# A change to a kernel

A Trainium2 kernel in raw Bass. Each change is traced through the code before it is run; then its result is given, and at the end why.

## The inputs

From the reference program:

~~~python
kernel_name = 'mk_gnn_resnorm_d2_gnn_r64_9135b1'
~~~

The reference program's inputs, by name, type and shape:

~~~text
x: float32 [50000, 128]
src: int32 [12500]
dst: int32 [12500]
edge_type_8: int32 [12500]
L0_gnn_W_emb: float32 [128, 128]
L0_gnn_b_emb: float32 [128]
L0_gnn_bases: float32 [2, 4, 128, 128]
L0_gnn_w_coe: float32 [2, 8, 4]
L0_gnn_self_loop: float32 [2, 128, 128]
L0_gnn_bn_gamma: float32 [2, 128]
L0_gnn_bn_beta: float32 [2, 128]
L0_gnn_bn_mean: float32 [2, 128]
L0_gnn_bn_var: float32 [2, 128]
L1_gnn_comp: float32 [8, 20]
L1_gnn_basis: float32 [20, 128, 128]
L1_gnn_root: float32 [128, 128]
L1_gnn_bias1: float32 [128]
L1_gnn_gat_w: float32 [128, 128]
L1_gnn_att_src: float32 [4, 32]
L1_gnn_att_dst: float32 [4, 32]
L1_gnn_gat_bias: float32 [128]
~~~

## The kernel

This version passes the check below. Parts that the changes do not touch are left out, as marked.

~~~python
import concourse.bass as bass
from concourse import mybir
from contextlib import ExitStack
from itertools import islice
def gnn_program(nc, x, src, dst, etype, W_emb, b_emb, bases, w_coe, self_loop, bn_gamma, bn_beta,
                bn_mean, bn_var, comp, basis, root, bias1, gat_w, att_src, att_dst, gat_bias, out):
    f32, bf16, i32, u8 = mybir.dt.float32, mybir.dt.bfloat16, mybir.dt.int32, mybir.dt.uint8
    ALU, ACT, AX = mybir.AluOpType, mybir.ActivationFunctionType, mybir.AxisListType
    P = 128
    N, D = x.shape
    E = src.shape[0]
    R = comp.shape[0]
# ... lines 13 to 24 left out
    GRP = [[(t, min(4, T - t)) for t in range(0, T, 4)]] * 4
    NG = [len(g) for g in GRP]
    FIRST = [sum(NG[:l]) for l in range(5)]
# ... lines 28 to 30 left out
    SUB = 3
    NSUB = NT // SUB
    assert NSUB * SUB == NT
    SW = SUB * D
    REST = N - NT * P
    RING = 4
    XRING = 3
    DENSE_STEPS = range(-2, NSUB + 5)
    OFF_B0 = 0
    OFF_B1 = OFF_B0 + D
    OFF_B2 = OFF_B1 + D
    BRW = OFF_B2 + D
    ctx = ExitStack()
    with ctx:
        def sb(name, shape, dt=f32):
            return ctx.enter_context(nc.sbuf_tensor(name, shape, dt))
        def sem(name):
            return ctx.enter_context(nc.semaphore(name))
# ... lines 49 to 61 left out
        sm_d = dram("sm_d", (N, 1), i32)
# ... lines 63 to 70 left out
        G = sb("G", [P, T * D])
        g3 = G[:, :].rearrange("p (t f) -> p t f", f=D)
# ... lines 73 to 77 left out
        XT, XDT, SUM, HT, (HM, ST) = ([EW[:, (2 * i + k) * 512:(2 * i + k + 1) * 512] for k in range(2)] for i in range(5))
        XS = (HM, ST)
        OT = [CBM[:, k * 512:(k + 1) * 512] for k in range(4)]
        XB = [sb(f"XB{k}", [P, SW]) for k in range(XRING)]
        Z = [sb(f"Z{k}", [P, SW]) for k in range(RING)]
# ... lines 83 to 90 stand in the diff
        V = [sb("V0", [P, B * D]), sb("V1", [P, B * D]), sb("V2", [P, R * D])]
# ... lines 92 to 97 stand in the diff
        TYP = [sb(f"TYP{k}", [P, 512], u8) for k in range(2)]
        KC = sb("KC", [P, D + 1])
# ... lines 100 to 102 left out
        src_i = sb("src_i", [P, T], i32)
        lead_i = sb("lead_i", [P, T], i32)
        slot_i = sb("slot_i", [P, T], i32)
# ... lines 106 to 122 left out
        (Wemb, rt, gbb, attb, wcb, slf, sc, vt, wT, wbc, BR, BRV, Cm, IM, tmp, FBC, fld, bs, bn4) = places(
            CBM, P, [D, D, D, 2 * D, 2 * R * B, 2 * D, 2 * D, 2 * D, 2 * D, 2 * P, BRW, B * D, P, D, D, 2 * T, 2 * T, 2 * B * D, 8 * D])
# ... lines 125 to 152 left out
            CBM[:, 2 * T * H:], T, [H * P] * 6 + [H * T] * 4 + [T] * 2 + [P] * 2 + [H] * 2 + [2 * H] * 2 + [T])
        EA, ESR = places(xT3, P, [T * H] * 2)
        AS, = places(V[2], P, [T * H])
        DG, CX, PN, PF, CM = (DG0, DG1), (CX0, CX1), (PN0, PN1), (PF0, PF1), (CM0, CM1)
        BK = [ctx.enter_context(nc.psum_tensor(f"BK{k}", [P, 512], f32)) for k in range(8)]
        edge_tiles_set, edges_loaded, weights_loaded = sem("edge_tiles_set"), sem("edges_loaded"), sem("weights_loaded")
        ident_ready, edge_prep, edge_columns, carry_masks = (sem(n) for n in ("ident_ready", "edge_prep", "edge_columns", "carry_masks"))
        indices_ready, index_consts, table_filled = (sem(n) for n in ("indices_ready", "index_consts", "table_filled"))
        flags_ready, flags_stored, flags_loaded = (sem(n) for n in ("flags_ready", "flags_stored", "flags_loaded"))
        places_zeroed, count_ends, counts_carried = (sem(n) for n in ("places_zeroed", "count_ends", "counts_carried"))
        coefs_ready, coefs_stored, coefs1_ready, coefs1_stored = (sem(n) for n in ("coefs_ready", "coefs_stored", "coefs1_ready", "coefs1_stored"))
        parts_ready, bias_parts, bias_parts_stored = sem("parts_ready"), sem("bias_parts"), sem("bias_parts_stored")
        weight_products, act_weights, dve_weights = (sem(n) for n in ("weight_products", "act_weights", "dve_weights"))
        dense_weights, dense_products, bias_ready = (sem(n) for n in ("dense_weights", "dense_products", "bias_ready"))
        blocks_zeroed, bases_loaded, bases_combined, parts_taken, parts_stored, parts_moved, relation_done = (
            sem(n) for n in ("blocks_zeroed", "bases_loaded", "bases_combined", "parts_taken", "parts_stored", "parts_moved", "relation_done"))
        pool_tick, dve_order = sem("pool_tick"), sem("dve_order")
        slots_set, slots_found = sem("slots_set"), sem("slots_found")
        gathered = [sem(f"gathered{k}") for k in range(8)]
        x_loaded = [sem(f"x_loaded{k}") for k in range(XRING)]
        out_stored = [sem(f"out_stored{k}") for k in range(RING)]
        x_transposed, xT_copied, h1_made, hT_ready, h2_made = (sem(n) for n in ("x_transposed", "xT_copied", "h1_made", "hT_ready", "h2_made"))
        p_ready, p_squared, q_made, z_ready, z_squared, out_ready = (sem(n) for n in ("p_ready", "p_squared", "q_made", "z_ready", "z_squared", "out_ready"))
        y_mean2, y_variance, y_deviation, y_scale = (sem(n) for n in ("y_mean2", "y_variance", "y_deviation", "y_scale"))
        z_variance, z_deviation, z_scale = (sem(n) for n in ("z_variance", "z_deviation", "z_scale"))
        src_transposed, srcT_ready, dst_transposed, dstT_ready = (sem(n) for n in ("src_transposed", "srcT_ready", "dst_transposed", "dstT_ready"))
        coefs_loaded = [sem(f"coefs_loaded{k}") for k in range(3)]
        types_loaded = [sem(f"types_loaded{k}") for k in range(2)]
        typed_rows, half_used, scores_taken, scores_summed = (sem(n) for n in ("typed_rows", "half_used", "scores_taken", "scores_summed"))
        coefs_applied, products_made, sums_ready, nodesT_ready = (sem(n) for n in ("coefs_applied", "products_made", "sums_ready", "nodesT_ready"))
        rows_made, rows_taken, back_made, back_taken, masked = (sem(n) for n in ("rows_made", "rows_taken", "back_made", "back_taken", "masked"))
        bias_rows = [sem(f"bias_rows{k}") for k in range(2)]
        nodesT_stored = sem("nodesT_stored")
        nodesT_loaded = [sem(f"nodesT_loaded{k}") for k in range(2)]
        x_kept = [sem(f"x_kept{k}") for k in range(4)]
        x_back = [sem(f"x_back{k}") for k in range(2)]
        table_stored = sem("table_stored")
        y_stored = sem("y_stored")
        stats_ready, deviations_ready, shift_ready, rows_normal = (sem(n) for n in ("stats_ready", "deviations_ready", "shift_ready", "rows_normal"))
        attention_pe, attention_act, attention_dve = (sem(n) for n in ("attention_pe", "attention_act", "attention_dve"))
        node_parts, node_ends, edges_weighted = (sem(n) for n in ("node_parts", "node_ends", "edges_weighted"))
        weighted, weightedT, sums_back, finals_loaded = sem("weighted"), sem("weightedT"), sem("sums_back"), [sem(f"finals_loaded{k}") for k in range(2)]
        final_stats, final_deviations, final_shift, final_rows = (sem(n) for n in ("final_stats", "final_deviations", "final_shift", "final_rows"))
        scattered = [sem(f"scattered{k}") for k in range(4)]
        def schedule():
            ks = iter(DENSE_STEPS)
# ... lines 199 to 209 left out
            rest = list(ks)
# ... lines 211 to 214 left out
        DENSE = {0: lambda s: 3 if s < 12 else 1, "relations": 0, "between": (0, 13, 2), 1: lambda s: 1 + int(s % 3 == 0), 2: lambda s: 0}
        ITEMS = schedule()
        def first_products(s):
            ks = [k for kind, l, i, steps in ITEMS for k in steps if (l, i) <= (2, s) and kind != "scores"]
            return min(ks[-1] + 2, NSUB + 1)
# ... lines 220 to 225 stand in the diff
        def group(l, g):
            t0, w = GRP[l][g]
            return FIRST[l] + g, t0, w, w * P
# ... lines 229 to 234 left out
        BATCHES = ([(kind, g) for g in range(NG[0]) for kind in ("x", "node")]
# ... lines 236 to 238 left out
        for i, (kind, g) in enumerate(BATCHES):
# ... lines 240 to 242 left out
        def landed(eng, kind, g):
            s, _, after = GATHER[kind, g]
            eng.wait_ge(s, after)
        def bc_mid(a, n):
            return a.unsqueeze(1).broadcast_to([a.shape[0], n, a.shape[1]])
        def bc_in(a, n):
            return a.unsqueeze(2).broadcast_to([a.shape[0], a.shape[1], n])
        def cut(a, f):
            return a.rearrange("p (b f) -> p b f", f=f)
# ... lines 252 to 271 left out
        def _(sp):
# ... lines 273 to 287 left out
            def dense(k):
                if (a := sub(k, 1)) and a[0] + XRING <= NSUB:
                    q, _, _ = a
                    sp.wait_ge(x_transposed, q + 1)
                    load_x(q + XRING)
                if (a := sub(k, -4)):
                    q, y, _ = a
                    sp.wait_ge(out_ready, q + 1)
                    if q == NSUB:
                        sp.dma_start(out[NT * P:N, :], Z[y][P - REST:P, 0:D]).then_inc(out_stored[y], 16)
# ... lines 298 to 333 left out
            def load_coefficients(l, g):
                n, t0, w, c = group(l, g)
                buf, done, _ = ring_of(n)
                sp.dma_start(cut(buf[:, 0:B * c], c), bcast(cb_d[l][:, t0 * P:t0 * P + c])).then_inc(done, 16)
            def load_types(g):
# ... lines 339 to 342 left out
                else:
                    sp.wait_ge(products_made, FIRST[2])
                sp.dma_start(TYP[k][:, 0:c], bcast(ty_d[0, t0 * P:t0 * P + c])).then_inc(types_loaded[k], 16)
                sp.dma_start(CI[k][:, 0:c], bcast(ci_d[0, t0 * P:t0 * P + c])).then_inc(types_loaded[k], 16)
            def next_coefficients(l, s):
                for g in ((0, 1) if l == 0 and s == -1 else (s + 2,)):
                    n = FIRST[l] + g
                    if n < FIRST[2] and (s >= 0 or l == 0) and s < NG[l]:
                        if n >= 3:
                            sp.wait_ge(products_made, n - 2)
# ... lines 353 to 355 left out
            def before(l, s):
# ... lines 357 to 366 left out
                if l == 0:
                    if s >= 1:
                        sp.wait_ge(products_made, n - 1)
# ... lines 370 to 372 left out
                    sp.dma_start(xs_d[t0 * P:t0 * P + c, :].rearrange("(t p) f -> p t f", p=P),
                                 g3[:, t0:t0 + w, :]).then_inc(x_kept[(s + 1) % 4], 16)
                if l == 1:
                    sp.wait_ge(products_made, n - 1)
# ... lines 377 to 383 left out
                    if s >= 1:
                        sp.wait_ge(rows_taken, n - 1)
                    sp.dma_start(cut(XS[k][:, 0:c], D), xs_d[t0 * P:t0 * P + c, :].rearrange("(t p) f -> p t f", p=P)
                                 ).then_inc(x_back[k], 16)
            def after(l, s):
                if l == 0 and 0 <= s - 1 < NG[l]:
                    n, t0, w, c = group(l, s - 1)
                    sp.wait_ge(masked, n + 1)
                    sp.dma_start(hT_d[:, t0 * P:t0 * P + c], HM[:, 0:c]).then_inc(nodesT_stored, 16)
                if l != 1 and 0 <= s - 1 < NG[l]:
                    n, t0, w, c = group(l, s - 1)
                    sp.wait_ge(back_taken, n + 1)
                    tab = h_d if l == 0 else l_d
                    sp.dma_start(tab[t0 * P:t0 * P + c, :].rearrange("(t p) f -> p t f", p=P),
                                 cut(ST[:, 0:c], D)).then_inc(table_stored, 16)
                if l == 1 and 0 <= s - 2 < NG[l]:
                    n, t0, w, c = group(l, s - 2)
                    sp.wait_ge(rows_normal, s)
                    sp.dma_start(y_d[t0 * P:t0 * P + c, :].rearrange("(t p) f -> p t f", p=P),
                                 xd3[:, t0:t0 + w, :]).then_inc(y_stored, 16)
            for kind, l, s, steps in ITEMS:
                if kind == "relations":
                    sp.wait_ge(coefs1_ready, 1)
# ... lines 407 to 415 stand in the diff
                n, t0, w, c = group(3, g)
                if g >= 2:
                    sp.wait_ge(weighted, g - 1)
                sp.dma_start(cut(XDT[g % 2][:, 0:c], D), l_d[t0 * P:t0 * P + c, :].rearrange("(t p) f -> p t f", p=P)
                             ).then_inc(finals_loaded[g % 2], 16)
        @block.gpsimd
        def _(g_):
# ... lines 423 to 429 left out
            g_.memset(ones3[:, :], 1.0).then_inc(pool_tick, 1)
# ... lines 431 to 438 left out
            g_.dma_start(sm_d[0:NT * P, :].rearrange("(p j) o -> p (j o)", p=P), big_i[:, 0:NT]).then_inc(table_filled, 16)
# ... lines 440 to 446 left out
            node_bound = g_.to_reg(N - 1)
            slot_bound = g_.to_reg(EP - 1)
            g_.wait_ge(indices_ready, 1)
            def gather(kind, g, table, idx, to, bound):
                s, before, _ = GATHER[kind, g]
                if before:
                    g_.wait_ge(s, before)
                for t in range(GRP[LAYER[kind]][g][0], sum(GRP[LAYER[kind]][g])):
                    g_.indirect_dma_start(
                        out=to[:, t, :], out_offset=None, in_=table,
                        in_offset=bass.IndirectOffsetOnAxis(ap=idx[:, t:t + 1], axis=0),
                        bounds_check=bound, oob_is_err=False).then_inc(s, 16)
# ... lines 459 to 465 left out
            for t in range(T):
                g_.indirect_dma_start(
                    out=sm_d, out_offset=bass.IndirectOffsetOnAxis(ap=lead_i[:, t:t + 1], axis=0),
                    in_=iota_i[:, t:t + 1], in_offset=None,
                    bounds_check=node_bound, oob_is_err=False).then_inc(slots_set, 16)
            g_.wait_ge(slots_set, T * 16)
            g_.wait_ge(flags_stored, 32)
            g_.wait_ge(relation_done, 3)
            for g in range(HALF - 3, NG[0]):
                first_gathers(g)
            def look_up(t):
                g_.indirect_dma_start(
# ... lines 478 to 484 stand in the diff
            g_.wait_ge(rows_taken, FIRST[1])
            g_.wait_ge(table_stored, NG[0] * 16)
            for g in range(NG[1]):
                if g >= EARLY:
                    g_.wait_ge(slots_found, sum(GRP[1][g]) * 16)
                gather("h", g, h_d, slot_i, g3, slot_bound)
                if EARLY + g < NG[1]:
                    t0, w = GRP[1][EARLY + g]
                    for t in range(t0, t0 + w):
                        look_up(t)
            g_.wait_ge(rows_normal, NG[1] + 1)
            g_.wait_ge(y_stored, NG[1] * 16)
            for g in range(NG[2]):
                gather("y", g, y_d, slot_i, g3, slot_bound)
            g_.wait_ge(rows_taken, FIRST[3])
            g_.wait_ge(table_stored, (NG[0] + NG[2]) * 16)
            for g in range(NG[2]):
                gather("l", g, l_d, slot_i, g3, slot_bound)
            for y in range(RING):
                g_.wait_ge(out_stored[y], len(range(y, NSUB + 1, RING)) * 16)
            for g in range(NG[3]):
                n, t0, w, c = group(3, g)
                g_.wait_ge(final_rows, g + 1)
                for t in range(w):
                    g_.indirect_dma_start(
                        out=out, out_offset=bass.IndirectOffsetOnAxis(ap=lead_i[:, t0 + t:t0 + t + 1], axis=0),
                        in_=OT[g % 4][:, t * D:(t + 1) * D], in_offset=None,
                        bounds_check=node_bound, oob_is_err=False).then_inc(scattered[g % 4], 16)
            for k in range(4):
                g_.wait_ge(scattered[k], sum(GRP[3][g][1] for g in range(k, NG[3], 4)) * 16)
        @block.tensor
        def _(pe):
# ... lines 517 to 546 left out
            nc.tensor.transpose(BK[4][:, 0:D], BR[:, OFF_B0:OFF_B0 + D], ident[:, :])
            nc.tensor.transpose(BK[4][:, D:2 * D], BR[:, OFF_B1:OFF_B1 + D], ident[:, :])
            nc.tensor.transpose(BK[4][:, 2 * D:3 * D], BR[:, OFF_B2:OFF_B2 + D], ident[:, :]).then_inc(weight_products, 1)
# ... lines 550 to 552 left out
            nc.tensor.matmul(BK[6][:, 0:1], M[0][:, :], b1p[:, :], start=True, stop=True).then_inc(dense_products, 1)
            pe.wait_ge(bias_ready, (3 + 3) * 16)
            pe.wait_ge(dense_weights, 7)
            def dense(k):
# ... lines 557 to 571 stand in the diff
                    q, y, n = a
                    pe.wait_ge(x_loaded[q % XRING], q // XRING * 16 + 16)
# ... lines 574 to 578 left out
                if (a := sub(k, 1)):
# ... lines 580 to 585 left out
                    nc.tensor.matmul(BK[5][:, 0:n * D], M[0][:, :], xT[q % 3][:, 0:n * D], start=True, stop=True).then_inc(h1_made, 1)
                if (a := sub(k, 0)):
# ... lines 588 to 591 left out
                    nc.tensor.matmul(BK[6][:, 0:n * D], M[1][:, :], hT[q % 2][:, 0:n * D], start=True, stop=True).then_inc(h2_made, 1)
            def transposes(l, g):
# ... lines 594 to 599 stand in the diff
                if l == 1:
                    return
# ... lines 602 to 607 left out
                if n >= 3:
                    pe.wait_ge(back_taken, FIRST[l] + max(g - 2, 0))
# ... lines 610 to 612 left out
            def messages(l, g):
# ... lines 614 to 632 left out
                else:
                    cb = cut(ring_of(n)[0][:, 0:B * c], c)
                    pe.wait_ge(coefs_applied, n + 1)
                    for b in range(B):
                        last = nc.tensor.matmul(u, V[l][:, b * D:(b + 1) * D], cb[:, b, :], start=False, stop=(b == B - 1))
                last.then_inc(products_made, 1)
# ... lines 639 to 650 stand in the diff
                pe.wait_ge(nodesT_ready, n + 1)
                pe.wait_ge(back_taken, n)
                if l != 1:
                    pe.wait_ge(dstT_ready, dst_count(l, min(g + 2, NG[l] - 1)) + 1)
                for t in range(w):
                    last = nc.tensor.transpose(BK[1][:, t * P:(t + 1) * P], HT[n % 2][:, t * P:(t + 1) * P], ident[:, :])
                if l == 2:
                    pe.wait_ge(hT_ready, first_products(g + 1))
                    for t in range(w):
                        o = SW + 2 * H * t
                        last = nc.tensor.matmul(BK[5][:, o:o + 2 * H], HT[n % 2][:, t * P:(t + 1) * P], A8[:, :],
                                                start=True, stop=True)
                last.then_inc(back_made, 1)
            for kind, l, s, steps in ITEMS:
                if kind == "relations":
                    pe.wait_ge(parts_moved, PART * 16)
# ... lines 667 to 678 stand in the diff
                    last.then_inc(weight_products, 1)
                    pe.wait_ge(relation_done, 2)
                if kind == "step":
                    if s + 1 < NG[l]:
# ... lines 683 to 688 stand in the diff
                    pe.wait_ge(attention_dve, 1)
                    pe.wait_ge(back_taken, FIRST[3])
# ... lines 691 to 695 left out
                    nc.tensor.transpose(BK[3][0:T, P + T:P + 2 * T], mk_out[:, :], ident[0:T, 0:T]).then_inc(node_parts, 1)
                if kind == "scores" and s == 4:
# ... lines 698 to 706 stand in the diff
            pe.wait_ge(scores_summed, NG[2])
            pe.wait_ge(attention_dve, 2)
# ... lines 709 to 747 left out
        def _(act):
# ... lines 749 to 752 left out
            for j in range(PART):
                act.dma_start(CB[j * R:(j + 1) * R, j * NB:(j + 1) * NB], comp).then_inc(bases_loaded, 16)
                act.dma_start(cut(BT[j * NB:(j + 1) * NB, :], D), basis[:, j * IP:(j + 1) * IP, :]).then_inc(bases_loaded, 16)
# ... lines 756 to 762 stand in the diff
                    q, y, n = a
                    act.wait_ge(y_variance, q + 1)
                    if q >= 2:
                        act.wait_ge(y_scale, q - 1)
                    nc.scalar.activation(sd1[q % 2][:, 0:n], var1[q % 2][:, 0:n], ACT.Sqrt, bias=eps[:, 0:1]).then_inc(y_deviation, 1)
                if (a := sub(k, -1)):
                    q, y, n = a
                    act.wait_ge(p_ready, q + 1)
                    nc.scalar.activation(p2[q % 2][:, 0:n * D], pT[q % 3][:, 0:n * D], ACT.Square).then_inc(p_squared, 1)
# ... lines 772 to 777 left out
                if (a := sub(k, 1)):
# ... lines 779 to 782 left out
                    nc.scalar.activation(hT[q % 2][:, 0:n * D], BK[5][:, 0:n * D], ACT.Relu, bias=b0c[:, 0:1]).then_inc(hT_ready, 1)
                if (a := sub(k, -3)):
                    q, y, n = a
                    act.wait_ge(z_variance, q + 1)
                    if q >= 2:
                        act.wait_ge(z_scale, q - 1)
                    nc.scalar.activation(sd2[q % 2][:, 0:n], zv[q % 2][:, 0:n], ACT.Sqrt, bias=eps[:, 0:1]).then_inc(z_deviation, 1)
                if (a := sub(k, -4)):
                    q, y, n = a
                    act.wait_ge(z_scale, q + 1)
# ... lines 793 to 795 left out
                    last.then_inc(out_ready, 1)
                if (a := sub(k, -2)):
                    q, y, n = a
                    act.wait_ge(z_ready, q + 1)
                    if q >= 2:
                        act.wait_ge(z_variance, q - 1)
                    nc.scalar.activation(z2[q % 2][:, 0:n * D], Z[y][:, 0:n * D], ACT.Square, scale=D ** -0.5).then_inc(z_squared, 1)
# ... lines 803 to 813 left out
            def transposed(l, g):
                n, t0, w, c = group(l, g)
                act.wait_ge(src_transposed, n + 1)
                nc.scalar.copy(XT[n % 2][:, 0:c], BK[0][:, 0:c]).then_inc(srcT_ready, 1)
# ... lines 818 to 820 left out
            def nodes(l, g):
                n, t0, w, c = group(l, g)
                act.wait_ge(sums_ready, n + 1)
                if n >= 2:
                    act.wait_ge(back_made, n - 1)
                    act.wait_ge(masked, min(n - 1, NG[0]))
                nc.scalar.activation(HT[n % 2][:, 0:c], SUM[n % 2][:, 0:c], ACT.Identity if l == 2 else ACT.Relu,
                                     bias=(b0e, b1p, b2c)[l][:, 0:1]).then_inc(nodesT_ready, 1)
            def take_rows(l, g):
                n, t0, w, c = group(l, g)
# ... lines 831 to 838 stand in the diff
                if dst_count(l, g):
                    act.wait_ge(table_stored, dst_count(l, g) * 16)
                if l == 2:
                    nc.scalar.copy(ADS.rearrange("p (h t) -> p t h", t=T)[:, t0:t0 + w, :],
                                   cut(BK[5][:, SW:SW + 2 * H * w], 2 * H)).then_inc(scores_taken, 1)
                nc.scalar.copy(ST[:, 0:c], BK[1][:, 0:c]).then_inc(back_taken, 1)
            def batch(j):
                lo = 0 if j < NG[1] else 4
                hi = 4 + GRP[1][j - 1][1] if j else GRP[1][j][1]
# ... lines 848 to 864 left out
            for kind, l, s, steps in ITEMS:
                if kind == "relations":
# ... lines 867 to 873 left out
                    nc.scalar.activation(XD[:, LATE * D:LATE_END * D], ident[:, 0:1].broadcast_to([P, (LATE_END - LATE) * D]),
                                         ACT.Copy, scale=0.0).then_inc(relation_done, 1)
                if kind == "step":
                    if s + 1 < NG[l]:
# ... lines 878 to 893 stand in the diff
            nc.scalar.activation(AL, AL, ACT.Exp)
            nc.scalar.activation(SF, SF, ACT.Exp).then_inc(attention_act, 1)
# ... lines 896 to 898 left out
            for g in range(0, NG[3] + 1):
                if g >= 1:
                    j, (_, w) = g - 1, GRP[3][g - 1]
                    i = j % 2 * 4
                    act.wait_ge(final_shift, g)
                    if j >= 4:
                        act.wait_ge(scattered[j % 4], sum(GRP[3][k][1] for k in range(j % 4, j, 4)) * 16)
# ... lines 906 to 915 left out
        def _(v):
# ... lines 917 to 931 left out
            nc.vector.scalar_tensor_tensor(out=lead, in0=fnx, scalar=float(BIG), in1=ef[:, 0:P],
                                           op0=ALU.mult, op1=ALU.add).then_inc(edge_prep, 1)
# ... lines 934 to 954 left out
            nc.vector.tensor_copy(ufl[:, R:2 * R], cut(F, P)[:, :, P - 1]).then_inc(count_ends, 1)
# ... lines 956 to 1006 left out
            nc.vector.tensor_tensor(cut(BRV, D), cut(BK[3][:, :], D), bc_mid(sc[:, 0:D], B), ALU.mult)
            nc.vector.tensor_tensor(M[0][:, :], BK[2][:, 0:D], sc[:, 0:D], ALU.mult)
            nc.vector.tensor_copy(M[2][:, :], BK[2][:, 2 * D:3 * D])
            nc.vector.tensor_tensor(BR[:, OFF_B0:OFF_B0 + D], BK[2][:, D:2 * D], sc[:, 0:D], ALU.mult)
            nc.vector.tensor_copy(BR[:, OFF_B1:OFF_B1 + D], vt[:, D:2 * D])
            nc.vector.tensor_tensor(attb[:, 0:D], attS[:, :], attb[:, D:2 * D], ALU.add)
            link(nc.vector.tensor_tensor(BR[:, OFF_B2:OFF_B2 + D], BK[2][:, 3 * D:4 * D], gbb, ALU.add))
            link(nc.vector.tensor_tensor(BR[:, OFF_B0:OFF_B0 + D], BR[:, OFF_B0:OFF_B0 + D], vt[:, 0:D], ALU.add))
            for a, m, to in ((ident[:, :], 0, A8[:, 0:H]), (ident[:, :], 1, A8[:, H:2 * H]), (gbb, 0, C8[:, 0:H]), (gbb, 0, C8[:, H:2 * H])):
                link(nc.vector.tensor_tensor(tmp, a, attb[:, m * D:(m + 1) * D], ALU.mult))
# ... lines 1017 to 1022 stand in the diff
            split(BRH, BRV[0:1, :], rest_b, bias_parts)
            link(nc.vector.tensor_copy(B3h[:, 0:BRW], BR[0:1, :]))
            nc.vector.tensor_tensor(bsp, BR[0:1, :], B3h[:, 0:BRW], ALU.subtract).then_inc(dve_weights, 2)
# ... lines 1026 to 1038 left out
            link(nc.vector.tensor_reduce(mean1[:, 1:2], BK[5][:, 0:D], AX.X, ALU.add))
            link(nc.vector.tensor_scalar(mean1[:, 1:2], mean1[:, 1:2], 1.0 / D, None, ALU.mult))
            nc.vector.memset(KC[:, D:D + 1], 1.0 / D)
            nc.vector.tensor_scalar(KC[:, 0:D], BK[5][:, 0:D], mean1[:, 1:2], None, ALU.subtract).then_inc(dense_weights, 1)
            v.wait_ge(dense_products, 2)
            nc.vector.tensor_tensor(b0c[:, :], b0e[:, :], BK[6][:, 0:1], ALU.subtract).then_inc(dense_weights, 1)
            def dense(k):
                a, b, c = sub(k, 0), sub(k, -2), sub(k, -3)
# ... lines 1047 to 1053 stand in the diff
                    v.wait_ge(z_squared, q + 1)
                    if q >= 2:
                        v.wait_ge(z_deviation, q - 1)
                    nc.vector.tensor_reduce(zv[q % 2][:, 0:n], cut(z2[q % 2][:, 0:n * D], D), AX.X, ALU.add).then_inc(z_variance, 1)
                if b:
                    q, y, n = b
                    v.wait_ge(y_deviation, q + 1)
                    nc.vector.reciprocal(rs1[q % 2][:, 0:n], sd1[q % 2][:, 0:n]).then_inc(y_scale, 1)
                if b:
                    q, y, n = b
                    v.wait_ge(y_scale, q + 1)
# ... lines 1065 to 1079 stand in the diff
                    if q >= 3:
# ... lines 1081 to 1086 stand in the diff
                cb = cut(buf[:, 0:B * c], c)
                v.wait_ge(done, value)
                v.wait_ge(srcT_ready, n + 1)
                nc.vector.tensor_tensor(cb, cb, bc_mid(XT[n % 2][:, 0:c], B), ALU.mult).then_inc(coefs_applied, 1)
            def rows_by_type(g):
                n, t0, w, c = group(2, g)
                v.wait_ge(types_loaded[g % 2], (g // 2 + 1) * 32)
                v.wait_ge(srcT_ready, n + 1)
                if g:
                    v.wait_ge(typed_rows, R * g)
                link(nc.vector.tensor_tensor(HM[:, 0:c], XT[n % 2][:, 0:c], CI[g % 2][:, 0:c], ALU.mult))
                for r in range(R):
                    q = g * 2 + r // B
                    if q < 3:
                        v.wait_ge(products_made, FIRST[2])
                    elif r % B == 0:
                        if q % 2:
                            v.wait_ge(half_used, (q - 3) // 2 + 1)
                        else:
# ... lines 1106 to 1111 stand in the diff
                if g >= 2:
                    v.wait_ge(scores_summed, g - 1)
                link(nc.vector.tensor_tensor(cut(XT[g % 2][:, 0:c], D), g3[:, t0:t0 + w, :], bc_mid(attS[:, :], w), ALU.mult))
                nc.vector.tensor_reduce(AS.rearrange("p (h t) -> p t h", t=T)[:, t0:t0 + w, :],
                                        XT[g % 2][:, 0:c].rearrange("p (t h d) -> p t h d", h=H, d=HD), AX.X, ALU.add).then_inc(scores_summed, 1)
            def segment_sums(l, g, source):
                n, t0, w, c = group(l, g)
                first = 0.0
                if g:
                    v.wait_ge(sums_ready, n)
# ... lines 1122 to 1127 stand in the diff
                if g:
                    v.wait_ge(nodesT_stored, g * 16)
                nc.vector.scalar_tensor_tensor(out=HM[:, 0:c], in0=FLG[:, t0 * P + 1:t0 * P + 1 + c], scalar=0.0,
                                               in1=HT[n % 2][:, 0:c], op0=ALU.is_equal, op1=ALU.mult).then_inc(masked, 1)
            def shift(j):
                lo, hi = (0 if j < NG[1] else 4), (4 + GRP[1][j - 1][1] if j else GRP[1][j][1])
# ... lines 1134 to 1136 left out
                link(nc.vector.reciprocal(rs[:, lo:hi], sd[:, lo:hi]))
# ... lines 1138 to 1142 left out
            def residual_rows(j):
                tiles_ = []
                if j < NG[1]:
                    n, t0, w, c = group(1, j)
                    v.wait_ge(rows_made, n + 1)
                    v.wait_ge(x_back[j % 2], (j // 2 + 1) * 16)
                    nc.vector.scalar_tensor_tensor(out=g3[:, t0:t0 + w, :], in0=cut(BK[3][:, 0:c], D), scalar=0.0,
                                                   in1=cut(XS[j % 2][:, 0:c], D), op0=ALU.max, op1=ALU.add).then_inc(rows_taken, 1)
                    tiles_ += [(g3[:, t0 + t, :], t) for t in range(w)]
                if j:
                    n, t0, w, c = group(1, j - 1)
                    v.wait_ge(back_made, n + 1)
                    nc.vector.tensor_tensor(xd3[:, t0:t0 + w, :], cut(BK[1][:, 0:c], D), xd3[:, t0:t0 + w, :], ALU.add).then_inc(back_taken, 1)
                    tiles_ += [(xd3[:, t0 + t, :], 4 + t) for t in range(w)]
                if j < NG[1]:
                    v.wait_ge(rows_taken, FIRST[1] + j + 1)
                if j:
                    v.wait_ge(back_taken, FIRST[1] + j)
# ... lines 1161 to 1168 left out
            def node_scores(part):
                own_score, node_score = VAL[:, H * T:2 * H * T], VAL[:, 0:H * T]
                if part == 0:
                    v.wait_ge(back_taken, FIRST[3])
# ... lines 1173 to 1175 left out
                    nc.vector.tensor_tensor(hT3(VAL), hT3(VAL), bc_mid(repm[:, :], 2 * H), ALU.mult).then_inc(attention_dve, 1)
# ... lines 1177 to 1181 left out
                elif part == 1:
# ... lines 1183 to 1192 left out
                    nc.vector.tensor_copy(CE[:, H:2 * H], cut(SF, P)[:, :, 0]).then_inc(node_ends, 1)
                else:
                    v.wait_ge(node_parts, 2)
                    link(nc.vector.tensor_copy(CO, BK[2][0:T, 0:2 * H]))
                    for k, a in enumerate((BA, SF)):
                        for h in range(H):
                            o = a[:, h * P:(h + 1) * P]
                            last = nc.vector.scalar_tensor_tensor(out=o, in0=lf[:, :], scalar=CO[:, k * H + h:k * H + h + 1], in1=o,
                                                                  op0=ALU.mult, op1=ALU.add)
                    link(last)
                    link(nc.vector.scalar_tensor_tensor(out=cut(BA, P), in0=bc_mid(own[:, :], H), scalar=NEG, in1=cut(BA, P),
                                                        op0=ALU.mult, op1=ALU.add))
                    v.sem_inc(attention_dve, 1)
            v.wait_ge(flags_loaded, 16)
            for kind, l, s, steps in ITEMS:
                if kind == "step":
                    if l == 0 and 0 <= s < 4:
                        edge_coefficients(TM, OHU, wcb1[:, :], 2 * s)
# ... lines 1211 to 1233 stand in the diff
                    residual_rows(s)
                if kind == "scores" and s:
                    if s == 1:
                        v.wait_ge(rows_made, FIRST[3])
                        v.wait_ge(products_made, FIRST[3])
# ... lines 1239 to 1267 left out
            nc.vector.tensor_copy(CE[:, 0:H], cut(FM, P)[:, :, P - 1]).then_inc(attention_dve, 1)
# ... lines 1269 to 1282 left out
            nc.vector.tensor_copy(CE[:, 0:H], cut(BM, P)[:, :, 0]).then_inc(attention_dve, 1)
# ... lines 1284 to 1347 left out
~~~

## The check

Each version is built for the chip and then run in the instruction-level simulator with its race detector on. The run must end, and the outputs must be finite and agree with the reference within bounds. A version can fail by a data race, a semaphore race, a deadlock, NaN or inf, wrong values, a read of memory that it has not written, or a refusal by the build. The simulator fills memory that was never written with NaN and refuses most reads of bytes that still belong to an earlier tile.

## Change 1, to the kernel above

~~~diff
--- before.py
+++ after.py
@@ -83,8 +83,9 @@
         xT3, pT3 = sb("xT3", [P, 3 * SW]), sb("pT3", [P, 3 * SW])
         xT, pT = ([a[:, k * SW:(k + 1) * SW] for k in range(3)] for a in (xT3, pT3))
         hT, p2, z2 = ([sb(f"{n}{k}", [P, SW]) for k in range(2)] for n in ("hT", "p2_", "z2_"))
-        m2, var1, sd1, rs1, zv, sd2, rs2 = ([sb(f"{n}_{k}", [P, SUB]) for k in range(2)]
-                                            for n in ("m2", "var1", "sd1", "rs1", "zv", "sd2", "rs2"))
+        small = sb("small", [P, 14 * SUB])
+        m2, var1, sd1, rs1, zv, sd2, rs2 = ([small[:, (2 * i + k) * SUB:(2 * i + k + 1) * SUB] for k in range(2)]
+                                            for i in range(7))
         ident = sb("ident", [P, P])
         ones3 = sb("ones3", [3, P], bf16)
         eps = sb("eps", [P, 1])
@@ -92,6 +93,7 @@
         M = [sb(f"M{l}", [P, D]) for l in range(3)]
         BVH = sb("BVH", [8 * B, D], bf16)
         A8 = sb("A8", [P, 2 * H])
+        B2R = sb("B2R", [P, D])
         C8 = sb("C8", [P, 2 * H])
         attS = sb("attS", [P, D])
         gw = sb("gw", [P, D])
@@ -220,6 +222,10 @@
         def scored(k):
             l, s = next((l, s) for kind, l, s, steps in ITEMS if k in steps)
             return 0 if l < 2 else min(max(s - 1, 0), NG[2]) if l == 2 else NG[2]
+        TURNS = {k - 2 for kind, l, i, steps in ITEMS for k in steps if l == 0 or (kind, l) == ("between", 1)}
+        OTHER_BANK = [q for q in sorted(TURNS) if q >= 0 and q % 2]
+        def norm_bank(q):
+            return BK[3] if q in OTHER_BANK else BK[7]
         def sub(k, o):
             q = k + o
             return (q, q % RING, SUB if q < NSUB else 1) if 0 <= q <= NSUB else None
@@ -407,9 +413,11 @@
                     sp.dma_start(cb_d[1].rearrange("b (t e) -> t b e", e=P), cut(TM, P)).then_inc(coefs1_stored, 16)
                 if kind == "step":
                     before(l, s)
+                if kind == "step" and l == 0:
+                    after(l, s)
                 for k in steps:
                     dense(k)
-                if kind == "step":
+                if kind == "step" and l:
                     after(l, s)
             sp.wait_ge(table_stored, (NG[0] + NG[2]) * 16)
             for g in range(NG[3]):
@@ -478,7 +486,7 @@
                     out=slot_i[:, t:t + 1], out_offset=None, in_=sm_d,
                     in_offset=bass.IndirectOffsetOnAxis(ap=src_i[:, t:t + 1], axis=0),
                     bounds_check=node_bound, oob_is_err=False).then_inc(slots_found, 16)
-            EARLY = 12
+            EARLY = 6
             for t in range(GRP[1][EARLY][0]):
                 look_up(t)
             g_.wait_ge(slots_found, GRP[1][EARLY][0] * 16)
@@ -557,15 +565,16 @@
                 if (a := sub(k, -2)):
                     q, y, n = a
                     pe.wait_ge(p_ready, q + 1)
-                    if q >= 1:
-                        pe.wait_ge(z_ready, q)
+                    bank = norm_bank(q)
+                    if (same := [j for j in range(q) if norm_bank(j) is bank]):
+                        pe.wait_ge(z_ready, same[-1] + 1)
                     for t in range(n):
-                        nc.tensor.matmul(BK[7][:, t * (D + 1):(t + 1) * (D + 1)], pT[q % 3][:, t * D:(t + 1) * D], KC[:, :],
+                        nc.tensor.matmul(bank[:, t * (D + 1):(t + 1) * (D + 1)], pT[q % 3][:, t * D:(t + 1) * D], KC[:, :],
                                          start=True, stop=True)
                     pe.wait_ge(p_squared, q + 1)
                     for t in range(n):
                         o = SUB * (D + 1) + t
-                        last = nc.tensor.matmul(BK[7][:, o:o + 1], p2[q % 2][:, t * D:(t + 1) * D], KC[:, D:D + 1],
+                        last = nc.tensor.matmul(bank[:, o:o + 1], p2[q % 2][:, t * D:(t + 1) * D], KC[:, D:D + 1],
                                                 start=True, stop=True)
                     last.then_inc(q_made, 1)
                 if (a := sub(k, 2)):
@@ -594,6 +603,10 @@
                 n, t0, w, c = group(l, g)
                 landed(pe, ("x", "h", "y")[l], g)
                 pe.wait_ge(srcT_ready, n)
+                if l == 0 and g >= 2:
+                    pe.wait_ge(rows_taken, g - 1)
+                if l == 1 and g == 0:
+                    pe.wait_ge(rows_taken, FIRST[1])
                 for t in range(w):
                     last = nc.tensor.transpose(BK[0][:, t * P:(t + 1) * P], g3[:, t0 + t, :], ident[:, :])
                 last.then_inc(src_transposed, 1)
@@ -639,12 +652,16 @@
             def rows(l, g):
                 n, t0, w, c = group(l, g)
                 b = B3[:, (OFF_B0, OFF_B1, OFF_B2)[l]:][:, 0:D]
-                pe.wait_ge(srcT_ready, n + 1)
+                pe.wait_ge(srcT_ready, min(n + 2, NG[0]) if l == 0 else n + 1)
                 pe.wait_ge(rows_taken, n)
-                nc.tensor.matmul(BK[3][:, 0:c], ones3[:, :], bc_mid(b, w), start=True, stop=False)
+                if l == 1 and g == 0:
+                    pe.wait_ge(z_ready, OTHER_BANK[-1] + 1)
+                bank = BK[3] if l else BK[0]
+                if l != 2:
+                    nc.tensor.matmul(bank[:, 0:c], ones3[:, :], bc_mid(b, w), start=True, stop=False)
                 for t in range(w):
-                    last = nc.tensor.matmul(BK[3][:, t * D:(t + 1) * D], XT[n % 2][:, t * P:(t + 1) * P], M[l][:, :],
-                                            start=False, stop=(t == w - 1))
+                    last = nc.tensor.matmul(bank[:, t * D:(t + 1) * D], XT[n % 2][:, t * P:(t + 1) * P], M[l][:, :],
+                                            start=(l == 2), stop=(l == 2 or t == w - 1))
                 last.then_inc(rows_made, 1)
             def back(l, g):
                 n, t0, w, c = group(l, g)
@@ -667,12 +684,13 @@
                     pe.wait_ge(srcT_ready, s + 1)
                     pe.wait_ge(dstT_ready, s + 1)
                     pe.wait_ge(back_taken, s - 1)
+                    pe.wait_ge(rows_taken, s)
                     for r in range(R):
                         last = nc.tensor.transpose(BK[r // 4][:, r % 4 * D:(r % 4 + 1) * D], Wr[:, r * D:(r + 1) * D], ident[:, :])
                     last.then_inc(weight_products, 1)
                     pe.wait_ge(act_weights, 4)
                     pe.wait_ge(sums_ready, s)
-                    pe.wait_ge(rows_taken, s)
+                    pe.wait_ge(z_ready, max(q for q in OTHER_BANK if q <= max(k for _, l_, s_, ks in ITEMS for k in ks if (l_, s_) < (0, s)) - 2) + 1)
                     for r in range(R):
                         last = nc.tensor.matmul(BK[2 + r // 4][:, r % 4 * D:(r % 4 + 1) * D], WrT[:, r * D:(r + 1) * D], gw[:, :],
                                                 start=True, stop=True)
@@ -683,6 +701,10 @@
                         transposes(l, s + 1)
                     if 0 <= s < NG[l]:
                         messages(l, s)
+                    if l == 0 and 0 <= s < NG[0]:
+                        rows(l, s)
+                    if l == 0 and 0 <= s - 1 < NG[0]:
+                        back(l, s - 1)
                 for k in steps:
                     dense(k)
                 if kind == "scores" and s == 2:
@@ -698,9 +720,9 @@
                     pe.wait_ge(node_ends, 1)
                     nc.tensor.matmul(BK[2][0:T, 0:2 * H], mk_out[:, :], CE[:, :], start=True, stop=True).then_inc(node_parts, 1)
                 if kind == "step":
-                    if l != 1 and 0 <= s - 1 < NG[l]:
+                    if l == 2 and 0 <= s - 1 < NG[l]:
                         back(l, s - 1)
-                    if 0 <= s < NG[l]:
+                    if l and 0 <= s < NG[l]:
                         rows(l, s)
                     if l == 1 and 0 <= s - 1 < NG[l]:
                         back(l, s - 1)
@@ -756,7 +778,7 @@
             def dense(k):
                 if (a := sub(k, -2)):
                     q, y, n = a
-                    mean = BK[7][:, 0:n * (D + 1)].rearrange("p (t f) -> p t f", f=D + 1)[:, :, D]
+                    mean = norm_bank(q)[:, 0:n * (D + 1)].rearrange("p (t f) -> p t f", f=D + 1)[:, :, D]
                     act.wait_ge(q_made, q + 1)
                     nc.scalar.activation(m2[q % 2][:, 0:n], mean, ACT.Square).then_inc(y_mean2, 1)
                 if (a := sub(k, -2)):
@@ -831,8 +853,7 @@
                 act.wait_ge(rows_made, n + 1)
                 if l == 0:
                     act.wait_ge(x_kept[g % 4], (g // 4 + 1) * 16)
-                nc.scalar.activation(g3[:, t0:t0 + w, :], cut(BK[3][:, 0:c], D), ACT.Copy if l == 2 else ACT.Relu
-                                     ).then_inc(rows_taken, 1)
+                nc.scalar.activation(g3[:, t0:t0 + w, :], cut(BK[0][:, 0:c], D), ACT.Relu).then_inc(rows_taken, 1)
             def take_back(l, g):
                 n, t0, w, c = group(l, g)
                 act.wait_ge(back_made, n + 1)
@@ -878,16 +899,20 @@
                         transposed(l, s + 1)
                     if l == 1 and 0 <= s - 1 <= NG[1]:
                         deviation(s - 1)
+                    if l == 0 and 0 <= s < NG[0]:
+                        take_rows(l, s)
+                    if l == 0 and 0 <= s - 1 < NG[0]:
+                        take_back(l, s - 1)
+                    if l == 0 and 0 <= s < NG[0]:
+                        nodes(l, s)
                 for i, k in enumerate(steps or [None]):
                     if k is not None:
                         dense(k)
-                    if i == 0 and kind == "step" and 0 <= s < NG[l]:
+                    if i == 0 and kind == "step" and l and 0 <= s < NG[l]:
                         nodes(l, s)
                 if kind == "step":
-                    if l != 1 and 0 <= s - 1 < NG[l]:
+                    if l == 2 and 0 <= s - 1 < NG[l]:
                         take_back(l, s - 1)
-                    if l != 1 and 0 <= s < NG[l]:
-                        take_rows(l, s)
                     if l == 1 and 0 <= s - 1 <= NG[1]:
                         normalize(s - 1)
             act.wait_ge(attention_dve, 4)
@@ -1017,6 +1042,7 @@
                 link(nc.vector.tensor_reduce(to, cut(tmp, HD), AX.X, ALU.add))
             nc.vector.tensor_scalar(Cm, ident[:, :], -1.0 / P, None, ALU.add).then_inc(dense_weights, 1)
             nc.vector.tensor_tensor(IM, M[2][:, :], ident[:, :], ALU.add).then_inc(dense_weights, 1)
+            nc.vector.tensor_copy(B2R[:, :], BR[:, OFF_B2:OFF_B2 + D])
             link(nc.vector.tensor_reduce(mean1[:, 0:1], BR[:, OFF_B2:OFF_B2 + D], AX.X, ALU.add))
             link(nc.vector.tensor_scalar(mean1[:, 0:1], mean1[:, 0:1], 1.0 / D, None, ALU.mult))
             nc.vector.tensor_scalar(bcB[:, :], BR[:, OFF_B2:OFF_B2 + D], mean1[:, 0:1], None, ALU.subtract).then_inc(dense_weights, 1)
@@ -1047,7 +1073,7 @@
                 if b:
                     q, y, n = b
                     v.wait_ge(y_mean2, q + 1)
-                    nc.vector.tensor_tensor(var1[q % 2][:, 0:n], BK[7][:, SUB * (D + 1):SUB * (D + 1) + n], m2[q % 2][:, 0:n],
+                    nc.vector.tensor_tensor(var1[q % 2][:, 0:n], norm_bank(q)[:, SUB * (D + 1):SUB * (D + 1) + n], m2[q % 2][:, 0:n],
                                             ALU.subtract).then_inc(y_variance, 1)
                 if c:
                     q, y, n = c
@@ -1065,15 +1091,9 @@
                     if q >= RING:
                         v.wait_ge(out_stored[y], q // RING * 16)
                     for t in range(n):
-                        last = nc.vector.scalar_tensor_tensor(out=Z[y][:, t * D:(t + 1) * D], in0=BK[7][:, t * (D + 1):t * (D + 1) + D],
+                        last = nc.vector.scalar_tensor_tensor(out=Z[y][:, t * D:(t + 1) * D], in0=norm_bank(q)[:, t * (D + 1):t * (D + 1) + D],
                                                               scalar=rs1[q % 2][:, t:t + 1], in1=bcB[:, :], op0=ALU.mult, op1=ALU.add)
                     last.then_inc(z_ready, 1)
-                if c:
-                    q, y, n = c
-                    v.wait_ge(z_deviation, q + 1)
-                    if q >= 2:
-                        v.wait_ge(out_ready, q - 1)
-                    nc.vector.reciprocal(rs2[q % 2][:, 0:n], sd2[q % 2][:, 0:n]).then_inc(z_scale, 1)
                 if a:
                     q, y, n = a
                     v.wait_ge(h2_made, q + 1)
@@ -1081,6 +1101,12 @@
                         v.wait_ge(q_made, q - 2)
                     nc.vector.scalar_tensor_tensor(out=pT[q % 3][:, 0:n * D], in0=BK[6][:, 0:n * D], scalar=b1n[:, 0:1],
                                                    in1=xT[q % 3][:, 0:n * D], op0=ALU.max, op1=ALU.add).then_inc(p_ready, 1)
+                if c:
+                    q, y, n = c
+                    v.wait_ge(z_deviation, q + 1)
+                    if q >= 2:
+                        v.wait_ge(out_ready, q - 1)
+                    nc.vector.reciprocal(rs2[q % 2][:, 0:n], sd2[q % 2][:, 0:n]).then_inc(z_scale, 1)
             def apply_coefficients(l, g):
                 n, t0, w, c = group(l, g)
                 buf, done, value = ring_of(n)
@@ -1106,6 +1132,10 @@
                             v.wait_ge(products_made, FIRST[2] + (q - 3) // 2 + 1)
                     nc.vector.scalar_tensor_tensor(out=TYPED[q % 3][:, r % B * 512:r % B * 512 + c], in0=TYP[g % 2][:, 0:c], scalar=float(r),
                                                    in1=HM[:, 0:c], op0=ALU.is_equal, op1=ALU.mult).then_inc(typed_rows, 1)
+            def biased_rows(g):
+                n, t0, w, c = group(2, g)
+                v.wait_ge(rows_made, n + 1)
+                nc.vector.tensor_tensor(g3[:, t0:t0 + w, :], cut(BK[3][:, 0:c], D), bc_mid(B2R[:, :], w), ALU.add).then_inc(rows_taken, 1)
             def source_scores(g):
                 n, t0, w, c = group(2, g)
                 landed(v, "l", g)
@@ -1122,6 +1152,12 @@
                     first = SUM[(n - 1) % 2][:, GRP[l][g - 1][1] * P - 1:GRP[l][g - 1][1] * P]
                 nc.vector.tensor_tensor_scan(SUM[n % 2][:, 0:c], FLG[:, t0 * P:t0 * P + c], source, first,
                                              ALU.mult, ALU.add).then_inc(sums_ready, 1)
+            def message_sums(l, g):
+                n, t0, w, c = group(l, g)
+                v.wait_ge(products_made, n + 1)
+                if n >= 2:
+                    v.wait_ge(nodesT_ready, n - 1)
+                segment_sums(l, g, BK[2][:, 0:c])
             def mask_nodes(g):
                 n, t0, w, c = group(0, g)
                 v.wait_ge(nodesT_ready, n + 1)
@@ -1211,23 +1247,23 @@
                         edge_coefficients(TM, OHU, wcb1[:, :], 2 * s + 1)
                         if s == 3:
                             nc.vector.tensor_tensor(cut(TM, P), cut(TM, P), bc_mid(nrm_late, B), ALU.mult).then_inc(coefs1_ready, 1)
+                    if l == 2 and 0 <= s - 1 < NG[2]:
+                        biased_rows(s - 1)
                     if s + 1 < NG[l]:
                         if l < 2:
                             apply_coefficients(l, s + 1)
                         else:
                             rows_by_type(s + 1)
+                    if l == 0 and 0 <= s < NG[l]:
+                        message_sums(l, s)
+                    if l == 0 and 0 <= s - 1 < NG[l]:
+                        mask_nodes(s - 1)
                 for i, k in enumerate(steps or [None]):
                     if k is not None:
                         dense(k)
                     if i == 0 and kind == "step":
-                        if 0 <= s < NG[l]:
-                            n, _, _, c = group(l, s)
-                            v.wait_ge(products_made, n + 1)
-                            if n >= 2:
-                                v.wait_ge(nodesT_ready, n - 1)
-                            segment_sums(l, s, BK[2][:, 0:c])
-                        if l == 0 and 0 <= s - 1 < NG[l]:
-                            mask_nodes(s - 1)
+                        if l and 0 <= s < NG[l]:
+                            message_sums(l, s)
                         if l == 1 and 0 <= s - 1 <= NG[1]:
                             shift(s - 1)
                 if kind == "step" and l == 1 and 0 <= s <= NG[1]:
~~~

### Trace

1. The diff, in order.
   - Seven pairs of [P,3] tensors become slices of `small`. `B2R` [P,D] is added.
   - `TURNS`, `OTHER_BANK` and `norm_bank` send some odd dense tiles to BK[3], the rest to BK[7].
   - SP runs `after(0,s)` before the dense work. `EARLY` goes from 12 to 6.
   - PE's norm matmuls use `bank`, with a new `z_ready` wait. `transposes` gains two `rows_taken` waits.
   - `rows(0,g)` targets BK[0]. `rows(2,g)` drops its bias matmul.
   - The relations item moves its `rows_taken` wait and adds a `z_ready` wait.
   - Layer 0's rows, back, take_rows, take_back, nodes, sums and mask move before dense.
   - ACT loses `take_rows` for layer 2; DVE gains `biased_rows`. The `rs2` reciprocal moves behind the `p_ready` instruction.

2. `small`: i runs 0..6 and k 0..1, so the last slice is columns 39:42 of 42. The slices are disjoint and 12 bytes wide, so fp32 alignment holds. `rs1[...][:, t:t+1]` is still a [P,1] scalar. Space: the new block replaces fourteen small tensors and `B2R` adds 512 bytes; the total cannot be formed from the printed lines.

3. `B2R`: who writes its source? `link(... BR[:, OFF_B2:...], BK[2][:, 3 * D:4 * D], gbb ...)` comes earlier, and linked instructions stand between. `bcB` is made from the same BR slice and used on all partitions against node rows, so BR is replicated per partition. The bias by plain fp32 add equals what `ones3` with B3 gave. The copy precedes the next `dense_weights` increment on the same engine, and BR is read again afterwards for B3, so CBM cannot have been reused yet.

4. BK[0] in layer 0. PE step s=0: `transposes(0,1)` writes BK[0], messages, then `rows(0,0)` waits `srcT_ready >= 2`, so ACT's copy of group 1 is finished. `take_rows(0,0)` reads BK[0] and makes `rows_taken` 1. Step 1: `transposes(0,2)` waits `rows_taken >= 1`. Middle, s=5: `transposes(0,6)` waits 5, but row groups 0..4 were taken by then and `rows(0,5)` is not yet issued. Last, g=NG[0]-1: `min(n + 2, NG[0])` gives NG[0], which is reachable. Layer 1's first transposes wait `rows_taken >= FIRST[1]`. Each access is ordered, so no bank conflict.

5. Accumulation in BK[0]: the bias matmul has `start=True` over 0:c and the rest accumulate. The Trainium skill's PSUM page says such a first matmul clears the bank's bits, and no transpose lies between. In layer 2 each matmul has `start=True` on its own columns and nothing accumulates later, so clearing the others' bits is harmless.

6. XT reuse: `rows(0,s)` reads XT[s%2]; ACT rewrites it for group s+2 only after `src_transposed`, whose PE instruction follows those matmuls in program order. DVE's read in `apply_coefficients(s)` is covered by `coefs_applied`, waited in `messages(0,s)`.

7. Norm banks. Columns reach 3*129+3 = 390, within 512. q=0 uses BK[7]; q=1 uses BK[3] with `same` empty; q=2 waits `z_ready >= 1`, q=3 waits 2. z of a tile follows its `m2` and `var1` reads by the chain y_mean2, y_variance, y_deviation, y_scale, so the bank is free. Did the old, stronger wait guard anything else? m2[q%2] is rewritten at q; ACT has already waited `y_variance` for q-1 in the previous dense step. p2 is rewritten after ACT's `q_made` wait for k-2. pT has its own `q_made` wait. Nothing opens.

8. BK[3] with other users. Setup reads it in `BRV`, before the increments behind `pe.wait_ge(dense_weights, 7)`. Other setup users are in omitted lines. The relations item writes BK[2] and BK[3] after waiting for the last odd q its earlier steps issued; `coefs1_ready` comes at step 3, so relations lies after it and the `max` is not empty. Afterwards PE waits `relation_done >= 2` before new dense work. `rows(1,0)` waits `z_ready >= OTHER_BANK[-1] + 1`; tiles from layer 1's own steps use BK[7]. Those z increments belong to earlier DVE items, so no wait on a later event.

9. Relations also transposes into BK[0] and BK[1]. `rows_taken >= s` now stands before it; groups 0..s-1 are taken in ACT steps up to s-1. `back_taken >= s-1` matches the s-1 back groups issued.

10. Cycle check of layer 0, step s. PE: transposes(s+1), messages(s), rows(s), back(s-1), dense. ACT: transposed(s+1), take_rows(s), take_back(s-1), nodes(s), dense. DVE: apply(s+1), sums(s), mask(s-1), dense. SP: before, after, dense. back(s-1) needs `nodesT_ready >= s`, from ACT step s-1. take_back(s-1) needs the table store of group s-2, from SP step s-1. mask(s-1) needs `nodesT_stored` for s-1 groups, same step. take_rows(s) needs `x_kept` of group s, from SP's `before` at s-1. At s=NG[0] only the back and mask parts remain. No loop found.

11. The `rs2` move: DVE at k now waits `h2_made >= k+1` before z_scale of k-3. PE's h2 for k needs `hT_ready` from ACT's dense(k-1). ACT before that point asks only for z_scale of k-4 or older. `z_deviation` for k-3 in ACT's dense(k) does not need z_scale of k-3. It holds.

12. `biased_rows(g)`: DVE at step g+1 waits `rows_made`, reads PSUM and SBUF (one PSUM operand, legal), writes g3. `rows(2,g+1)` waits `rows_taken >= FIRST[2]+g+1`, supplied at the start of DVE step g+1 and needing only PE step g. The last group is done at s=NG[2]. The gathers of `l_d` wait `rows_taken >= FIRST[3]`. rows_taken changes engine, but each increment follows the previous one through `rows_made`.

13. `EARLY` = 6: 24 tiles looked up and fully waited. At g=6 the wait is 28*16 while look-ups through group 11 (48 tiles) are issued. Can later increments fill it? The DMA page warns that DMAs sharing a semaphore can meet a partial wait early. With 12, g=12 waits 52*16 while later groups may be out, depending on T, which is not printed. `DENSE`'s split at s<12 fits more than 13 groups, in which case this partial wait has the same form as before; with exactly 13 it would be new. This stays open as a small risk.

14. Weighing: bank moves, counts and queue order close. The riskiest new access is `rows(0,g)` into BK[0], closed by `pe.wait_ge(srcT_ready, min(n + 2, NG[0]))` and `pe.wait_ge(rows_taken, g - 1)`. What remains is the partial `slots_found` wait and unseen setup users of BK[3]. The forecast is a pass.

Verdict before the run: it passes the check (chance of passing: 82 in 100).

### Result

The version failed with a semaphore race.

~~~text
SemaphoreRace: Pool (I-1702) waits for semaphore $139 slots_found >= 448, which can be met by Pool (I-1652) (incremented it to 400), Pool (I-1653) (incremented it to 416), Pool (I-1654) (incremented it to 432), Pool (I-1655) (incremented it to 448) and also by Pool (I-1697) (incremented it to 720), Pool (I-1698) (incremented it to 736), Pool (I-1699) (incremented it to 752), Pool (I-1700) (incremented it to 768): on hardware the wait may pass after either.
~~~

## Trying a fix

Step 13 left this open. `slots_found >= 448` is its wait at `g=6`; 400 to 448 come from group 6's look-ups, 720 to 768 from group 11's. A repair can order later look-ups after earlier completions: waiting for `t0 * 16` before issuing each group does so and keeps `EARLY = 6`.

~~~diff
--- before.py
+++ after.py
@@ -499,4 +499,5 @@
                 if EARLY + g < NG[1]:
                     t0, w = GRP[1][EARLY + g]
+                    g_.wait_ge(slots_found, t0 * 16)
                     for t in range(t0, t0 + w):
                         look_up(t)
~~~

Each added wait counts every look-up issued so far: 384 at `g=0`, 448 at `g=1`, 704 at `g=5`. Group 7's look-ups and all later ones then follow the increments that the 448 wait counts, so they cannot race with it. The look-ups need nothing produced after them, so no deadlock follows, and no space or semaphore is added. The risk left is a second fault among the change's bank moves that this race hid. Chance of passing: 88 in 100.

The patched version passed the check.

The run confirms that the added wait clears the reported race; the patched version was not run on a chip. The patch cures the fault, since each group of look-ups inside the loop is issued only after all earlier ones have landed. With all groups on `slots_found` and `EARLY = 6`, this order is what makes the partial counts definite. The gathers themselves need only their own columns, which a semaphore per group could give without it. `EARLY = 6` stays, but look-ups of different groups inside the loop no longer overlap. No other printed place needs mending.

## Why change 1 failed

An uncounted increment is harmless to a wait if it is ordered after the wait or after the increments that the wait counts; otherwise, with nothing else showing that the counted ones have landed, a wait such as this can pass on it. The Trainium skill's DMA page gives the basis: a DMA's engines finish independently.

A chip could be harmed too (not run): `gather("h", g, h_d, slot_i, g3, slot_bound)` could read `slot_i` columns that have not landed. The page reports stale data on trn2 from such sharing.

The trace in hindsight. Step 13 reached the place, had the right numbers and cited the right warning. It then let the race go as "a small risk" because `EARLY = 12` might have had the same form. That was not resolved, although the printed input sizes settle it: 12500 edges in tiles of 128 make 98 tiles, which are 25 groups. The hint taken from `DENSE` was no evidence: a split at `s < 12` fits 13 groups as well and does not point to more.

`GRP[1][EARLY][0]` with 12 needs at least 13 groups. With exactly 13, the wait at g=12 is for every look-up ever issued, since only group 12 follows the full 768 wait. With 14 or more it would be a partial wait; there are 25, and that version passed with it.

The count of groups was not needed for the verdict either: with at least 13, groups 7 to 11 are certainly issued, with no wait that covers them, by g=6. Step 14 nevertheless called `rows(0,g)` into BK[0] the riskiest access. The bank moves it closed are not what the message reports, and the patched version keeps them.

To carry over. When a look-ahead constant changes, recount at each wait how many DMAs on that semaphore are already issued. Where nothing else shows that the counted DMAs have landed, a wait for fewer than all of them identifies no particular DMA unless the later ones were issued after the counted increments had arrived; either order them so, or use one semaphore per in-flight slot, as the DMA page asks.
